# A change to a kernel

A Trainium2 kernel in raw Bass. Each change is traced through the code before it is run; then its result is given, and at the end why.

## The inputs

The reference program's inputs, by name, type and shape:

~~~text
x: float32 [32, 128, 512]
cond_1024: float32 [32, 512]
L0_cond_weight: float32 [512, 512]
L1_cond_Wx: float32 [512, 512]
L1_cond_Wh: float32 [512, 512]
L1_cond_b: float32 [512]
L2_cond_base_layer: float32 [512, 512]
L2_cond_w1: float32 [512, 512]
L2_cond_b1: float32 [512]
L2_cond_w2: float32 [512, 8192]
L2_cond_b2: float32 [8192]
L2_cond_ln_g: float32 [512]
L2_cond_ln_b: float32 [512]
L3_cond_Wx: float32 [512, 2048]
L3_cond_Wh: float32 [512, 2048]
L3_cond_b: float32 [2048]
~~~

## The kernel

This version passes the check below. Parts that the changes do not touch are left out, as marked.

~~~python
import concourse.bass as bass
from concourse import mybir
from contextlib import ExitStack
B, T, D, H, RANK = 32, 128, 512, 512, 8
P = 128
KC = D // P
STEPS = 4
TOK = STEPS * B
TILES = T // STEPS
LAG = 2
GATES = 4
GW = GATES * P
RH = RANK // 2
BH = B // 2
FB = P // KC
ZN = STEPS * BH
RING = 4
TOP = 13
WH3_TOP = 4
LEAST = 2.0 ** -30
X1_SHIFT = 5
X2_SHIFT = 6
Z_SHIFT = 23
X3_TOP = 2
X2_RING = 5
XT_RING = 4
LN_EPS = 1e-5
L0_EPS = 1e-8
def build(nc, xT, condT, cond, w0, wx1, wh1, b1T, base, hw1, hb1T, hw2, hb2, ln_g, ln_b, wx3, wh3, b3, out):
    fp32 = mybir.dt.float32
    fp16 = mybir.dt.float16
    i32 = mybir.dt.int32
    ALU = mybir.AluOpType
    ACT = mybir.ActivationFunctionType
    AX = mybir.AxisListType
    ctx = ExitStack()
    with ctx:
        def sb(name, shape, dt=fp32):
            return ctx.enter_context(nc.sbuf_tensor(name, shape, dt))
        def sem(name):
            return ctx.enter_context(nc.semaphore(name))
        def bank(name):
            return ctx.enter_context(nc.psum_tensor(name, [P, 512], fp32))
# ... lines 44 to 53 left out
        parts16 = big[:].rearrange("p s n -> p (s n)").bitcast(fp16).rearrange("p (s h n) -> p s h n", s=9, h=2)
        def wx3_part(part, k):
            return parts16[:, WX3_PARTS[k], part]
        def wh3_part(part, k):
            return parts16[:, WH3_PARTS[k], part]
        def wx3_staged(k):
            return big[:, WX3_STAGED[k]]
        def wh3_staged(k):
            return big[:, WH3_STAGED[k]]
# ... lines 63 to 74 left out
        rows = sb("rows", [P, 4, D])
# ... lines 76 to 94 left out
        m_part = sb("m_part", [P, XT_RING])
        m_all = sb("m_all", [P, XT_RING])
        m_least = sb("m_least", [P, 3])
        m_exp = sb("m_exp", [P, XT_RING, 3])
        m_scale = sb("m_scale", [P, XT_RING, 3])
        m_shift = sb("m_shift", [P, 3])
        tile_p = sb("tile_p", [P, XT_RING, 2])
        tile_s = sb("tile_s", [P, TILES, 5])
        tile_g = sb("tile_g", [P, TILES, 5])
        tile_un = sb("tile_un", [P, TILES, 3])
        unused = sb("unused", [P, 1])
        d_un = sb("d_un", [P, KC, B])
        x2_ring = sb("x2_ring", [P, X2_RING, KC * TOK])
        x2T = [x2_ring[:, q].rearrange("p (k t b) -> p k t b", k=KC, t=STEPS) for q in range(X2_RING)]
        b2_sb = x2_ring[0:2 * RANK, X2_RING - 1]
        gates_ring = sb("gates_ring", [P, 2, GW])
        gates_sb = [gates_ring[:, q] for q in range(2)]
        unused16 = gates_ring[:].rearrange("p q n -> p (q n)").bitcast(fp16)
        late = sb("late", [P, KC * D])
        x3T = [late[:, TOK * KC * q:TOK * KC * (q + 1)].rearrange("p (k t b) -> p k t b", k=KC, t=STEPS) for q in range(2)]
        kept = late[:, 1024:1024 + P]
        zm = sb("zm", [P, 2, STEPS, BH])
        zm16 = sb("zm16", [P, 2, 2, STEPS * BH], fp16)
        xT_sb = [sb(f"xT_sb{q}", [P, KC, STEPS, B]) for q in range(XT_RING)]
        xsT = sb("xsT", [P, KC, STEPS, B])
        x1T = [sb(f"x1T{q}", [P, KC, STEPS, B]) for q in range(2)]
        xw1T = sb("xw1T", [P, KC, STEPS, B])
        xs16 = sb("xs16", [P, 2, KC, TOK], fp16)
        x1_16 = sb("x1_16", [P, 2, KC, TOK], fp16)
        x2_16 = sb("x2_16", [P, 2, KC, TOK], fp16)
        b3_sb = rows[:, 0]
        x3_16 = [rows[:, 1 + q].bitcast(fp16).rearrange("p (h k n) -> p h k n", h=2, k=KC) for q in range(2)]
        x3_lr = rows[:, 3]
        rnn_half = sb("rnn_half", [P, KC, B])
        rnn_pre = sb("rnn_pre", [P, KC, B])
        newton = sb("newton", [P, KC, B])
        rnn_h16 = sb("rnn_h16", [P, KC, 2, B], fp16)
        cell = sb("cell", [P, P])
        added = sb("added", [P, P])
        cell_tanh = sb("cell_tanh", [P, P])
        lstm_h = sb("lstm_h", [P, P])
        lstm_hT = sb("lstm_hT", [P, KC, B])
        lstm_h16 = sb("lstm_h16", [P, 2, KC, B], fp16)
        folded = x1T[1][:].rearrange("p k t b -> p (k t b)")
        ysq, aeT, hyperT = (x[:].rearrange("p (k b) -> p k b", b=B) for x in (added, cell_tanh, lstm_h))
        var_d, root_d, newton_d = rnn_half[:], rnn_pre[:], newton[:]
        ps_l0 = bank("ps_l0")
# ... lines 142 to 145 left out
        ps_gates = [bank("ps_gates0"), bank("ps_gates1")]
# ... lines 147 to 161 left out
        ld_b3 = sem("ld_b3")
# ... lines 163 to 187 left out
        a_max_ready = sem("a_max_ready")
# ... lines 189 to 210 left out
        tile_s_ready = sem("tile_s_ready")
        tile_g_ready = sem("tile_g_ready")
        tile_un_ready = sem("tile_un_ready")
        xs_ready = sem("xs_ready")
        xs_hi_ready, xs_lo_ready = sem("xs_hi_ready"), sem("xs_lo_ready")
        x1_hi_ready, x1_lo_ready = sem("x1_hi_ready"), sem("x1_lo_ready")
        x2_hi_ready, x2_lo_ready = sem("x2_hi_ready"), sem("x2_lo_ready")
        zm_hi_ready, zm_lo_ready = sem("zm_hi_ready"), sem("zm_lo_ready")
        l0_ps = sem("l0_ps")
        l0_scaled = sem("l0_scaled")
        x1_ready = sem("x1_ready")
        xw1_ps = sem("xw1_ps")
        xw1_ready = sem("xw1_ready")
        z_ready = sem("z_ready")
        zm_ready = sem("zm_ready")
        base_ps, lr_ps = sem("base_ps"), sem("lr_ps")
        lr_ready = sem("lr_ready")
        x3_ready = sem("x3_ready")
        x3_hi_ready, x3_lo_ready = sem("x3_hi_ready"), sem("x3_lo_ready")
        rnn_ps = sem("rnn_ps")
        rnn_half_ready = sem("rnn_half_ready")
        rnn_pre_ready = sem("rnn_pre_ready")
        rnn_h_ready = sem("rnn_h_ready")
        rnn_hi_ready = sem("rnn_hi_ready")
        rnn_lo_ready = sem("rnn_lo_ready")
        x2_ready = sem("x2_ready")
        gates_ps = sem("gates_ps")
        gates_ready = sem("gates_ready")
        gates_acted = sem("gates_acted")
        added_ready = sem("added_ready")
        cell_ready = sem("cell_ready")
        cell_tanh_ready = sem("cell_tanh_ready")
        lstm_h_ready = sem("lstm_h_ready")
        lstm_hT_ready = sem("lstm_hT_ready")
        lstm_hi_ready = sem("lstm_hi_ready")
        lstm_lo_ready = sem("lstm_lo_ready")
        out_ready = sem("out_ready")
        def a_turned(n, half):
            return ps_turned[n][:].rearrange("p (c b) -> p c b", b=B)[:, :, BH * half:BH * half + BH]
        def a_part(a, n, half):
            return a[:, half, 2 * n:2 * n + 2].rearrange("p k c -> p (k c)").rearrange("p (c b) -> p c b", b=BH)
        def by_row(w):
            return w.rearrange("(p k) n -> p k n", k=KC)
        def by_block(x, j):
            return x.rearrange("(f k) j n -> j f k n", k=KC)[j]
        def columns(x):
            return x.rearrange("p (q c) -> p c q", c=KC)
        def loaded_columns(w, oc):
            return w.rearrange("p (k q c) -> p k q c", k=KC, c=KC)[:, :, :, oc]
        def loaded(w):
            return w.rearrange("p (k n) -> p k n", k=KC)
        def flat(w):
            return w.rearrange("p k n -> p (k n)")
        def chunks_of(half):
            return slice(half * KC // 2, (half + 1) * KC // 2)
        def columns_of(half):
            return slice(half * KC * GW // 2, (half + 1) * KC * GW // 2)
        block = ctx.enter_context(nc.Block())
        AHEAD = STEPS * LAG
        def in_l0(i):
            return i + 1 < TILES
        def in_rnn(i):
            return i < TILES
        def in_l2(i):
            return i - LAG + 1 < TILES
        def wait(engine, sem_, value):
            if value > 0:
                engine.wait_ge(sem_, value)
        def x_landed(engine, c):
            engine.wait_ge(ld_x[c % XT_RING], 16 * KC * (c // XT_RING + 1))
        @block.sync
        def _(sp):
            def load_weight(w, slot, landed):
                sp.dma_start(big[:, slot].rearrange("p (k n) -> p k n", k=KC), by_row(w)).then_inc(landed, 16)
            def load_x(c):
                for j in range(KC):
                    sp.dma_start(xT_sb[c % XT_RING][FB * j:FB * j + FB].rearrange("p k t b -> p k (t b)"),
                                 by_block(xT[c].rearrange("p j t b -> p j (t b)"), j)).then_inc(ld_x[c % XT_RING], 16)
            def load_w2(n):
                q, k = n // KC, n % KC
                sp.dma_start(ring[:, n % RING].rearrange("p (j n) -> p j n", j=RH),
                             hw2[q // 2, RH * (q % 2):RH * (q % 2 + 1), P * k:P * k + P].rearrange("j p n -> p j n"))\
                  .then_inc(ld_ring[n % RING], 16)
# ... lines 294 to 311 left out
            for k in range(KC):
# ... lines 313 to 320 left out
                sp.dma_start(wh3_staged(k), by_row(wh3)[:, k]).then_inc(ld_wh3[k], 16)
            sp.dma_start(late[:].rearrange("p (k n) -> p k n", k=KC), by_row(base)).then_inc(ld_base, 16)
            for n in range(2 * RING, 4 * KC):
                sp.wait_ge(w2_used, n - RING + 1)
# ... lines 325 to 327 left out
            for j in range(KC):
                sp.dma_start(b3_sb[B * j:B * j + B], b3[j].partition_broadcast(B)).then_inc(ld_b3, 16)
            sp.wait_ge(x1_ready, 1)
            load_x(XT_RING)
# ... lines 332 to 341 left out
            for q in range(2):
                sp.wait_ge(st_out[q], 16 * KC * TILES // 2)
        @block.gpsimd
        def _(pool):
            MAX = bass.bass_isa.ReduceOp.max
            nc.gpsimd.memset(ident[:], 0.0).then_inc(ident_cleared, 1)
            nc.gpsimd.memset(cell[:], 0.0).then_inc(consts_ready, 1)
            pool.wait_ge(ident_cleared, 1)
            nc.gpsimd.affine_select(out=ident[:], in_=ident[:], compare_op=ALU.not_equal, fill=1.0, base=0,
                                    pattern=[[-1, P]], channel_multiplier=1).then_inc(consts_ready, 1)
            def spread(columns):
                nc.gpsimd.partition_all_reduce(absmax_all[:, columns], absmax[:, columns], P, MAX)\
                  .then_inc(absmax_spread, 1)
            def spread_x(column, n):
                columns = slice(column, column + n)
                nc.gpsimd.partition_all_reduce(m_all[:, columns], m_part[:, columns], P, MAX).then_inc(m_spread, n)
            def xs(c):
                x_landed(pool, c)
                pool.wait_ge(xs_lo_ready, c)
                nc.gpsimd.tensor_tensor(xsT[:], xT_sb[c % XT_RING][:], ysT[:].unsqueeze(2).broadcast_to([P, KC, STEPS, B]),
                                        ALU.mult).then_inc(xs_ready, 1)
# ... lines 363 to 391 left out
        def _(act):
            def high(out_, in_, scale):
                return nc.scalar.activation(out_, in_, ACT.Copy, scale=scale)
            def squares(out_, in_, column):
                return nc.scalar.activation(out_, in_, ACT.Square, accum_out=absmax[:, column:column + 1]).then_inc(sq_ready, 1)
            def unused_squares(in_, column, count):
                act.wait_ge(sq_ready, count)
                squares(unused16, in_, column)
            def w0_high(half):
                act.wait_ge(w0_scale_ready, 1)
                high(w0_hi[:, chunks_of(half)], loaded(big[:, W0_SLOT])[:, chunks_of(half)], s_w0).then_inc(w0_hi_ready, 1)
            def wx1_high(half):
                act.wait_ge(wx1_scale_ready, 1)
                high(wx1_hi[:, chunks_of(half)], loaded(big[:, WX1_SLOT])[:, chunks_of(half)], s_wx1).then_inc(wx1_hi_ready, 1)
            def wh1_high(oc):
                act.wait_ge(wh1_scale_ready, 1)
                high(wh1_hi[:, :, P * oc:P * oc + P], loaded_columns(big[:, WH1_SLOT], oc), s_wh1).then_inc(wh1_hi_ready, 1)
            def xs_high(c):
                act.wait_ge(tile_s_ready, c + 1)
                act.wait_ge(xs_ready, c + 1)
                wait(act, l0_ps, c)
                high(xs16[:, 0], xsT[:].rearrange("p k t b -> p k (t b)"), tile_s[:, c, 0:1]).then_inc(xs_hi_ready, 1)
            def x1_high(c):
                act.wait_ge(x1_ready, c + 1)
                wait(act, xw1_ps, c)
                high(x1_16[:, 0], x1T[c % 2][:].rearrange("p k t b -> p k (t b)"), tile_s[:, c, 1:2])\
                    .then_inc(x1_hi_ready, 1)
            def wx3_squares(k):
                act.wait_ge(ld_wx3[k], 16)
                unused_squares(wx3_staged(k), 8 + k, 3 + k)
            def wh3_squares(k):
                act.wait_ge(ld_wh3[k], 16)
                unused_squares(wh3_staged(k), 12 + k, 3 + KC + k)
            def base_squares():
                act.wait_ge(base_ready, KC)
                unused_squares(late[:], 4, 3 + 2 * KC)
            def wx3_high(k, half):
                if k == 0 and half == 0:
                    act.wait_ge(wx3_scale_ready, 1)
                    act.wait_ge(dsum_parts, 1)
                wait(act, wx3_lo_ready, 2 * k - 1)
                high(wx3_part(0, k)[:, columns_of(half)], wx3_staged(k)[:, columns_of(half)], s_wx3).then_inc(wx3_hi_ready, 1)
            def wh3_high(k, half):
                if k == 0 and half == 0:
                    act.wait_ge(wh3_scale_ready, 1)
                    act.wait_ge(wx3_lo_ready, 2 * KC)
                wait(act, wh3_lo_ready, 2 * k - 1)
                high(wh3_part(0, k)[:, columns_of(half)], wh3_staged(k)[:, columns_of(half)], s_wh3).then_inc(wh3_hi_ready, 1)
            def copy_rows(q):
                act.wait_ge(w2_used, KC * (q + 1))
                nc.scalar.activation(rows[:, q], ps_rows[q][:], ACT.Copy).then_inc(rows_ready, 1)
            def a_high():
                act.wait_ge(a_scale_ready, 1)
                for n in range(2):
                    act.wait_ge(a_ps, n + 1)
                    for half in range(2):
                        high(a_part(a_hi, n, half), a_turned(n, half), s_a).then_inc(a_hi_ready, 1)
            def base_high(half):
                act.wait_ge(base_scale_ready, 1)
                high(base_hi[:, chunks_of(half)], loaded(late[:])[:, chunks_of(half)], s_base).then_inc(base_hi_ready, 1)
            def b_high():
                act.wait_ge(b_scale_ready, 1)
                for half in range(2):
                    act.wait_ge(b_ps, half + 1)
                    high(b_hi[:, half].rearrange("p (q c) -> p q c", q=KC), columns(ps_b[half][:]), s_b).then_inc(b_hi_ready, 1)
            def zm_high(a):
                act.wait_ge(zm_ready, a + 1)
                high(zm16[:, 0], zm[:].rearrange("p h t b -> p h (t b)"), 2.0 ** -Z_SHIFT).then_inc(zm_hi_ready, 1)
            def x2_high(a):
                act.wait_ge(x2_ready, a + 1)
                act.wait_ge(tile_s_ready, a + 1)
                wait(act, base_ps, a)
                high(x2_16[:, 0], x2T[a % X2_RING].rearrange("p k t b -> p k (t b)"), tile_s[:, a, 2:3])\
                    .then_inc(x2_hi_ready, 1)
            def low_rank_share(a):
                act.wait_ge(tile_un_ready, a + 1)
                act.wait_ge(lr_ps, a + 1)
                wait(act, x3_ready, a)
                high(x3_lr, ps_lr[:], tile_un[:, a, 2:3]).then_inc(lr_ready, 1)
            def x3_high(a):
                act.wait_ge(tile_g_ready, 2 * (a + 1))
                act.wait_ge(x3_ready, a + 1)
                high(x3_16[a % 2][:, 0].rearrange("p k n -> p (k n)"), x3T[a % 2].rearrange("p k t b -> p (k t b)"),
                     tile_g[:, a, 0:1]).then_inc(x3_hi_ready, 1)
            def rnn(r):
                i, s = r // STEPS, r % STEPS
                h = x2T[i % X2_RING][:, :, s]
                act.wait_ge(rnn_pre_ready, r + 1)
                if s == 0:
                    wait(act, x2_lo_ready, i - X2_RING + 1)
                nc.scalar.activation(h, rnn_pre[:], ACT.Tanh).then_inc(rnn_h_ready, 1)
                act.wait_ge(rnn_h_ready, r + 1)
                high(rnn_h16[:, :, 0], h, s_h).then_inc(rnn_hi_ready, 1)
            def lstm(t):
                gates = gates_sb[t % 2]
                act.wait_ge(gates_ready, 2 * t + 1)
                nc.scalar.activation(gates[:, 0:2 * P], gates[:, 0:2 * P], ACT.Sigmoid).then_inc(gates_acted, 1)
                act.wait_ge(gates_ready, 2 * t + 2)
                nc.scalar.activation(gates[:, 3 * P:GW], gates[:, 3 * P:GW], ACT.Tanh).then_inc(gates_acted, 1)
                nc.scalar.activation(gates[:, 2 * P:3 * P], gates[:, 2 * P:3 * P], ACT.Sigmoid).then_inc(gates_acted, 1)
                act.wait_ge(cell_ready, t + 1)
                nc.scalar.activation(cell_tanh[:], cell[:], ACT.Tanh).then_inc(cell_tanh_ready, 1)
                following = min((t + 1) // STEPS, TILES - 1)
                act.wait_ge(tile_g_ready, 2 * (following + 1))
                act.wait_ge(lstm_hT_ready, t + 1)
                high(lstm_h16[:, 0], lstm_hT[:], tile_g[:, following, 1:2]).then_inc(lstm_hi_ready, 1)
            for j in range(KC):
                act.dma_start(condT_sb[FB * j:FB * j + FB], by_block(condT, j)).then_inc(ld_cond, 16)
            act.dma_start(ln_rows[:, 0], cond).then_inc(ld_rows, 16)
            act.dma_start(ln_rows[:, 1], ln_g.partition_broadcast(B)).then_inc(ld_rows, 16)
            act.dma_start(ln_rows[:, 2], ln_b.partition_broadcast(B)).then_inc(ld_rows, 16)
            act.dma_start(hb1T_sb[:], hb1T).then_inc(ld_rows, 16)
            act.wait_ge(ln_var_ready, 1)
            nc.scalar.activation(ln_s[:, 1:2], ln_s[:, 0:1], ACT.Sqrt).then_inc(ln_root_ready, 1)
            act.wait_ge(ld_w0, 16)
            squares(big[:, SQ_SLOT], big[:, W0_SLOT], 1)
            act.wait_ge(ld_wx1, 16)
            unused_squares(big[:, WX1_SLOT], 2, 1)
            act.wait_ge(aeT_ps, 1)
            nc.scalar.activation(aeT, ps_z[:, 0:P].rearrange("p (k b) -> p k b", b=B), ACT.Copy).then_inc(aeT_ready, 1)
            act.wait_ge(dsum_parts, 1)
            nc.scalar.activation(folded, ps_x3[:], ACT.Copy).then_inc(dsum_moved, 1)
            act.wait_ge(ld_wh1, 16)
            unused_squares(big[:, WH1_SLOT], 3, 2)
            w0_high(0)
            xs_high(0)
            w0_high(1)
# ... lines 519 to 527 left out
            act.wait_ge(h_scale_ready, 1)
            high(rnn_h16[:, :, 0], condT_sb[:], s_h).then_inc(h0_hi, 1)
            act.wait_ge(u_ready, 1)
            nc.scalar.activation(hyperT, hyperT, ACT.Gelu).then_inc(hyper_ready, 1)
# ... lines 532 to 559 left out
            x2_high(0)
            base_high(0)
            base_high(1)
            rnn(5)
            wx3_high(3, 0)
            wx3_high(3, 1)
            copy_rows(2)
            wh3_high(0, 0)
            rnn(6)
            wh3_high(0, 1)
            zm_high(0)
            wh3_high(1, 0)
            wh3_high(1, 1)
            wh3_high(2, 0)
            copy_rows(3)
            wh3_high(2, 1)
            wh3_high(3, 0)
            nc.scalar.activation(unused[:], s_h, ACT.Sigmoid)
            b_high()
            act.wait_ge(tile_g_ready, 2)
            high(lstm_h16[:, 0], condT_sb[:], tile_g[:, 0, 1:2]).then_inc(lstm_hi_ready, 1)
            wh3_high(3, 1)
            low_rank_share(0)
            x3_high(0)
            rnn(7)
            x2_high(1)
            for i in range(LAG, TILES + LAG):
                a1, c = i - LAG + 1, i + 1
                for s in range(STEPS):
                    t, r = STEPS * (i - LAG) + s, STEPS * i + s
                    lstm(t)
                    if in_rnn(i):
                        rnn(r)
                    if in_l2(i) and s == 0:
                        zm_high(a1)
                    if in_l0(i) and s == 0:
                        xs_high(c)
                    if in_l2(i) and s == 1:
                        low_rank_share(a1)
                        x3_high(a1)
                    if in_l0(i) and s == 2:
                        x1_high(c)
                if in_l2(i + 1):
                    x2_high(a1 + 1)
        @block.vector
        def _(dve):
            links = [0]
            def linked(ins):
                links[0] += 1
                ins.then_inc(dve_set, 1)
                dve.wait_ge(dve_set, links[0])
            def exponents(out_, in_):
                return nc.vector.tensor_scalar(out_.bitcast(i32), in_.bitcast(i32), 0x7F800000, None, ALU.bitwise_and)
            def over_power(out_, in_, top):
                return nc.vector.tensor_scalar(out_.bitcast(i32), in_.bitcast(i32), -1.0, float((127 + 127 + top) << 23),
                                               ALU.mult, ALU.add)
            def half_exponents(x):
                linked(nc.vector.tensor_scalar(x.bitcast(i32), x.bitcast(i32), 0.5, float(127 << 22), ALU.mult, ALU.add))
                linked(exponents(x, x))
            def low(out_, in_, scale, hi):
                return nc.vector.scalar_tensor_tensor(out_, in_, scale, hi, ALU.mult, ALU.subtract)
            def magnitude(column, x):
                return nc.vector.tensor_reduce(absmax[:, column:column + 1], x, AX.X, ALU.max, apply_absolute_value=True)
            def x_magnitude(c, column):
                x_landed(dve, c)
                nc.vector.tensor_reduce(m_part[:, column:column + 1], xT_sb[c % XT_RING][:].rearrange("p k t b -> p (k t b)"),
                                        AX.X, ALU.max, apply_absolute_value=True).then_inc(m_ready, 1)
            def xs(c):
                x_landed(dve, c)
                wait(dve, xs_lo_ready, c)
                nc.vector.tensor_tensor(xsT[:], xT_sb[c % XT_RING][:], ysT[:].unsqueeze(2).broadcast_to([P, KC, STEPS, B]),
                                        ALU.mult).then_inc(xs_ready, 1)
# ... lines 632 to 647 left out
            def tile_undo(c, n, column):
                cols = slice(column, column + n)
                dve.wait_ge(tile_s_ready, c + n)
                linked(nc.vector.tensor_tensor(tile_p[:, cols], tile_s[:, c:c + n, 0:2],
                                               scales[:, 1:3].unsqueeze(1).broadcast_to([P, n, 2]), ALU.mult))
                linked(over_power(tile_s[:, c:c + n, 3:5], tile_p[:, cols], 0))
            def w0_low(half):
                dve.wait_ge(w0_hi_ready, half + 1)
                low(flat(w0_lo[:, chunks_of(half)]), flat(loaded(big[:, W0_SLOT])[:, chunks_of(half)]), s_w0,
                    flat(w0_hi[:, chunks_of(half)])).then_inc(w0_lo_ready, 1)
            def wx1_low(half):
                dve.wait_ge(wx1_hi_ready, half + 1)
                low(flat(wx1_lo[:, chunks_of(half)]), flat(loaded(big[:, WX1_SLOT])[:, chunks_of(half)]), s_wx1,
                    flat(wx1_hi[:, chunks_of(half)])).then_inc(wx1_lo_ready, 1)
            def wh1_low(oc):
                dve.wait_ge(wh1_hi_ready, oc + 1)
                low(wh1_lo[:, :, P * oc:P * oc + P], loaded_columns(big[:, WH1_SLOT], oc), s_wh1,
                    wh1_hi[:, :, P * oc:P * oc + P]).then_inc(wh1_lo_ready, 1)
            def xs_low(c):
                dve.wait_ge(xs_hi_ready, c + 1)
                low(xs16[:, 1], xsT[:].rearrange("p k t b -> p k (t b)"), tile_s[:, c, 0:1], xs16[:, 0])\
                    .then_inc(xs_lo_ready, 1)
            def x1(c):
                linked(nc.vector.tensor_scalar(d_un[:], dT[:], tile_s[:, c, 3:4], None, ALU.mult))
                wait(dve, x2_ready, c - 1)
                dve.wait_ge(l0_ps, c + 1)
                nc.vector.tensor_tensor(x1T[c % 2][:], ps_l0[:].rearrange("p (k t b) -> p k t b", t=STEPS, b=B),
                                        d_un[:].unsqueeze(2).broadcast_to([P, KC, STEPS, B]), ALU.mult)\
                  .then_inc(l0_scaled, 1)
                dve.wait_ge(l0_scaled, c + 1)
                nc.vector.tensor_tensor(x1T[c % 2][:], x1T[c % 2][:], xT_sb[c % XT_RING][:], ALU.add).then_inc(x1_ready, 1)
            def x1_low(c):
                dve.wait_ge(x1_hi_ready, c + 1)
                low(x1_16[:, 1], x1T[c % 2][:].rearrange("p k t b -> p k (t b)"), tile_s[:, c, 1:2], x1_16[:, 0])\
                    .then_inc(x1_lo_ready, 1)
            def xw1(c):
                dve.wait_ge(xw1_ps, c + 1)
                nc.vector.scalar_tensor_tensor(xw1T[:].rearrange("p k t b -> p k (t b)"),
                                               ps_l1[:].rearrange("p (k n) -> p k n", k=KC), tile_s[:, c, 4:5],
                                               b1T_sb[:].unsqueeze(2).broadcast_to([P, KC, TOK]), ALU.mult, ALU.add)\
                  .then_inc(xw1_ready, 1)
            def rnn_sums(r):
# ... lines 690 to 694 left out
                nc.vector.scalar_tensor_tensor(rnn_half[:], sums[:, :, 1], un_rnn[:], xw1T[:, :, s],
                                               ALU.mult, ALU.add).then_inc(rnn_half_ready, 1)
                dve.wait_ge(rnn_half_ready, r + 1)
                nc.vector.scalar_tensor_tensor(rnn_pre[:], sums[:, :, 0], un_rnn[:], rnn_half[:],
                                               ALU.mult, ALU.add).then_inc(rnn_pre_ready, 1)
            def rnn_out(r):
                i, s = r // STEPS, r % STEPS
                dve.wait_ge(rnn_hi_ready, r + 1)
                nc.vector.scalar_tensor_tensor(rnn_h16[:, :, 1], x2T[i % X2_RING][:, :, s], s_h, rnn_h16[:, :, 0],
                                               ALU.mult, ALU.subtract).then_inc(rnn_lo_ready, 1)
            def x2(i):
                dve.wait_ge(rnn_lo_ready, STEPS * (i + 1))
                nc.vector.tensor_tensor(x2T[i % X2_RING], x2T[i % X2_RING], x1T[i % 2][:], ALU.add).then_inc(x2_ready, 1)
            def l3_scale(n, columns, top):
                linked(nc.vector.tensor_reduce(l3_exps[:, n:n + 1], absmax_all[:, columns], AX.X, ALU.max))
                linked(nc.vector.tensor_scalar(l3_exps[:, n:n + 1], l3_exps[:, n:n + 1], LEAST ** 2, None, ALU.max))
                linked(exponents(l3_exps[:, n:n + 1], l3_exps[:, n:n + 1]))
                half_exponents(l3_exps[:, n:n + 1])
                return over_power(l3_scales[:, n:n + 1], l3_exps[:, n:n + 1], top)
            def wx3_scale():
                dve.wait_ge(absmax_spread, 5)
                l3_scale(0, slice(8, 12), TOP).then_inc(wx3_scale_ready, 1)
            def wx3_low(k, half):
                dve.wait_ge(wx3_hi_ready, 2 * k + half + 1)
                if half == 0:
                    wait(dve, wx3_lo_ready, 2 * k)
                low(wx3_part(1, k)[:, columns_of(half)], wx3_staged(k)[:, columns_of(half)], s_wx3,
                    wx3_part(0, k)[:, columns_of(half)]).then_inc(wx3_lo_ready, 1)
            def wh3_scale():
                dve.wait_ge(absmax_spread, 7)
                l3_scale(1, slice(12, 16), WH3_TOP).then_inc(wh3_scale_ready, 1)
                dve.wait_ge(wh3_scale_ready, 1)
                dve.wait_ge(wx3_scale_ready, 1)
# ... lines 728 to 732 left out
            def wh3_low(k, half):
                dve.wait_ge(wh3_hi_ready, 2 * k + half + 1)
                if half == 0:
                    wait(dve, wh3_lo_ready, 2 * k)
                low(wh3_part(1, k)[:, columns_of(half)], wh3_staged(k)[:, columns_of(half)], s_wh3,
                    wh3_part(0, k)[:, columns_of(half)]).then_inc(wh3_lo_ready, 1)
            def a_magnitude():
                dve.wait_ge(rows_ready, 2)
                magnitude(6, a_rows.rearrange("p h n -> p (h n)")).then_inc(a_max_ready, 1)
            def a_scale():
                dve.wait_ge(absmax_spread, 6)
                linked(nc.vector.tensor_scalar(exps[:, 6:7], absmax_all[:, 6:7], LEAST, None, ALU.max))
                nc.vector.tensor_scalar(bounds[:, 1:2], exps[:, 6:7], float(D * RANK), None, ALU.mult)
                linked(exponents(exps[:, 6:7], exps[:, 6:7]))
                over_power(s_a, exps[:, 6:7], TOP).then_inc(a_scale_ready, 1)
            def a_low():
                for n in range(2):
                    dve.wait_ge(a_hi_ready, 2 * n + 2)
                    for half in range(2):
                        low(a_part(a_lo, n, half), a_turned(n, half), s_a, a_part(a_hi, n, half)).then_inc(a_lo_ready, 1)
            def base_diagonal():
                dve.wait_ge(ld_base, 16)
                for k in range(KC):
                    own = columns(late[:, D * k:D * k + D])[:, k]
                    nc.vector.scalar_tensor_tensor(own, ident[:], 2.0, own, ALU.mult, ALU.add).then_inc(base_ready, 1)
            def base_scale():
                dve.wait_ge(absmax_spread, 8)
# ... lines 760 to 764 left out
            def base_low(half):
                dve.wait_ge(base_hi_ready, half + 1)
                low(flat(base_lo[:, chunks_of(half)]), flat(loaded(late[:])[:, chunks_of(half)]), s_base,
                    flat(base_hi[:, chunks_of(half)])).then_inc(base_lo_ready, 1)
            def b_magnitude(q):
                dve.wait_ge(rows_ready, q + 1)
                magnitude(14 + q, rows[:, q]).then_inc(b_max_ready, 1)
            def b_scale():
                dve.wait_ge(absmax_spread, 9)
                linked(nc.vector.tensor_reduce(exps[:, 5:6], absmax_all[:, 16:18], AX.X, ALU.max))
                linked(nc.vector.tensor_scalar(exps[:, 8:9], exps[:, 5:6], LEAST, None, ALU.max))
                linked(exponents(exps[:, 8:9], exps[:, 8:9]))
                over_power(s_b, exps[:, 8:9], TOP).then_inc(b_scale_ready, 1)
# ... lines 778 to 787 left out
            def gate_scales(a):
                nc.vector.tensor_scalar(tile_g[:, a, 0:1], tile_s[:, a, 2:3], q_scale[:, 1:2], x3_cap[:], ALU.mult, ALU.min)\
                  .then_inc(tile_g_ready, 1)
                nc.vector.tensor_tensor(tile_g[:, a, 3:5], tile_s[:, a, 2:3].broadcast_to([P, 2]), sum_link[:], ALU.mult)
                dve.wait_ge(tile_g_ready, 2 * a + 1)
                nc.vector.tensor_tensor(tile_g[:, a, 1:3], tile_g[:, a, 0:1].broadcast_to([P, 2]), link[:], ALU.mult)\
                  .then_inc(tile_g_ready, 1)
                dve.wait_ge(tile_g_ready, 2 * a + 2)
                over_power(tile_un[:, a], tile_g[:, a, 2:5], 0).then_inc(tile_un_ready, 1)
            def b_low():
                for half in range(2):
                    dve.wait_ge(b_hi_ready, half + 1)
                    low(b_lo[:, half].rearrange("p (q c) -> p q c", q=KC), columns(ps_b[half][:]), s_b,
                        b_hi[:, half].rearrange("p (q c) -> p q c", q=KC))\
                        .then_inc(b_lo_ready, 1)
            def x2_low(a):
                dve.wait_ge(x2_hi_ready, a + 1)
                low(x2_16[:, 1], x2T[a % X2_RING].rearrange("p k t b -> p k (t b)"), tile_s[:, a, 2:3], x2_16[:, 0])\
                    .then_inc(x2_lo_ready, 1)
            def mask_z(a):
                dve.wait_ge(z_ready, a + 1)
                nc.vector.tensor_tensor(zm[:].rearrange("p h t b -> p (h t) b"),
                                        ps_z[:, 0:TOK].rearrange("p (n b) -> p n b", b=BH),
                                        same_b[:].unsqueeze(1).broadcast_to([P, 2 * STEPS, BH]), ALU.mult)\
                  .then_inc(zm_ready, 1)
            def zm_low(a):
                dve.wait_ge(zm_hi_ready, a + 1)
                low(zm16[:, 1], zm[:].rearrange("p h t b -> p h (t b)"), 2.0 ** -Z_SHIFT, zm16[:, 0]).then_inc(zm_lo_ready, 1)
            def x3(a):
                x3_flat = x3T[a % 2].rearrange("p k t b -> p (k t b)")
                dve.wait_ge(tile_un_ready, a + 1)
                wait(dve, st_out[a % 2], 16 * KC * (a // 2))
                dve.wait_ge(base_ps, a + 1)
                dve.wait_ge(lr_ready, a + 1)
                nc.vector.scalar_tensor_tensor(x3_flat, ps_x3[:], tile_un[:, a, 1:2], x3_lr, ALU.mult, ALU.add)\
                  .then_inc(x3_ready, 1)
                dve.wait_ge(x3_hi_ready, a + 1)
                low(x3_16[a % 2][:, 1].rearrange("p k n -> p (k n)"), x3_flat, tile_g[:, a, 0:1],
                    x3_16[a % 2][:, 0].rearrange("p k n -> p (k n)")).then_inc(x3_lo_ready, 1)
            def lstm_gates(t):
                a, gates = t // STEPS, gates_sb[t % 2]
                dve.wait_ge(gates_ps, t + 1)
                dve.wait_ge(tile_un_ready, a + 1)
                for half in (slice(0, 2 * P), slice(2 * P, GW)):
                    nc.vector.scalar_tensor_tensor(gates[:, half], ps_gates[t % 2][:, half], tile_un[:, a, 0:1],
                                                   b3_sb[:, half], ALU.mult, ALU.add).then_inc(gates_ready, 1)
                dve.wait_ge(gates_acted, 3 * t + 2)
                nc.vector.tensor_tensor(kept, gates[:, P:2 * P], cell[:], ALU.mult)
                nc.vector.tensor_tensor(added[:], gates[:, 0:P], gates[:, 3 * P:GW], ALU.mult).then_inc(added_ready, 1)
                dve.wait_ge(added_ready, t + 1)
                nc.vector.tensor_tensor(cell[:], kept, added[:], ALU.add).then_inc(cell_ready, 1)
                dve.wait_ge(gates_acted, 3 * t + 3)
                dve.wait_ge(cell_tanh_ready, t + 1)
                nc.vector.tensor_tensor(lstm_h[:], gates[:, 2 * P:3 * P], cell_tanh[:], ALU.mult).then_inc(lstm_h_ready, 1)
                dve.wait_ge(lstm_h_ready, t + 1)
                nc.vector.transpose(lstm_hT[:], columns(lstm_h[:])).then_inc(lstm_hT_ready, 1)
            def lstm_out(t):
                a, s = t // STEPS, t % STEPS
                following = min((t + 1) // STEPS, TILES - 1)
                dve.wait_ge(lstm_hi_ready, t + 2)
                nc.vector.scalar_tensor_tensor(lstm_h16[:, 1], lstm_hT[:], tile_g[:, following, 1:2], lstm_h16[:, 0],
                                               ALU.mult, ALU.subtract).then_inc(lstm_lo_ready, 1)
                nc.vector.tensor_tensor(x3T[a % 2][:, :, s], lstm_hT[:], x3T[a % 2][:, :, s], ALU.add).then_inc(out_ready, 1)
            nc.vector.memset(m_least[:, 0:2], LEAST)
            nc.vector.memset(m_least[:, 2:3], 1.0)
            nc.vector.memset(m_shift[:, 1:2], 2.0 ** -X1_SHIFT)
            nc.vector.memset(m_shift[:, 2:3], 2.0 ** -X2_SHIFT)
            dve.wait_ge(consts_ready, 2)
            nc.vector.tensor_reduce(fold[:], ident[:].rearrange("p (k b) -> p b k", b=B), AX.X, ALU.add).then_inc(folds_ready, 1)
            nc.vector.tensor_reduce(same_b[:], ident[:].rearrange("p (g b) -> p b g", b=BH), AX.X, ALU.add)\
              .then_inc(folds_ready, 1)
            nc.vector.tensor_copy(half_ident[:].rearrange("p h (j b) -> p h j b", j=RH),
                                  ident[:].rearrange("p (j h b) -> p h j b", j=RH, h=2)).then_inc(folds_ready, 1)
            dve.wait_ge(ld_cond, 16 * KC)
            nc.vector.tensor_scalar(ysT[:], condT_sb[:], float(D) ** -0.5, None, ALU.mult).then_inc(ys_ready, 1)
            magnitude(0, condT_sb[:].rearrange("p k b -> p (k b)")).then_inc(cond_max_ready, 1)
            dve.wait_ge(ys_ready, 1)
            nc.vector.tensor_tensor(ysq, ysT[:], ysT[:], ALU.mult).then_inc(ys_ready, 1)
            dve.wait_ge(ld_rows, 64)
            linked(nc.vector.bn_stats(stats, ln_rows[:, 0]))
            linked(nc.vector.bn_aggr(moments, stats))
            nc.vector.tensor_scalar(ln_s[:, 0:1], moments[:, 1:2], LN_EPS, None, ALU.add).then_inc(ln_var_ready, 1)
            x_magnitude(0, 0)
            dve.wait_ge(ln_root_ready, 1)
            linked(nc.vector.reciprocal(ln_s[:, 1:2], ln_s[:, 1:2]))
            linked(nc.vector.tensor_tensor(ln_s[:, 2:3], ln_s[:, 1:2], ln_s[:, 1:2], ALU.mult))
            linked(nc.vector.tensor_tensor(ln_s[:, 2:3], ln_s[:, 2:3], ln_s[:, 0:1], ALU.mult))
            linked(nc.vector.tensor_scalar(ln_s[:, 2:3], ln_s[:, 2:3], -0.5, 1.5, ALU.mult, ALU.add))
            linked(nc.vector.tensor_tensor(ln_s[:, 3:4], ln_s[:, 2:3], ln_s[:, 1:2], ALU.mult))
            linked(nc.vector.tensor_scalar(ae, ln_rows[:, 0], moments[:, 0:1], ln_s[:, 3:4], ALU.subtract, ALU.mult))
            linked(nc.vector.tensor_tensor(ae, ae, ln_rows[:, 1], ALU.mult))
            nc.vector.tensor_tensor(ae, ae, ln_rows[:, 2], ALU.add).then_inc(ae_ready, 1)
            xs(0)
            weight_scale(1, 1, w0_scale_ready)
# ... lines 882 to 903 left out
            nc.vector.tensor_tensor(hyperT, ps_l1[:, 0:P].rearrange("p (k b) -> p k b", b=B),
                                    hb1T_sb[:].unsqueeze(2).broadcast_to([P, KC, B]), ALU.add).then_inc(u_ready, 1)
            wx1_low(0)
            wx1_low(1)
# ... lines 908 to 973 left out
            zm_low(0)
            wh3_low(1, 0)
            rnn_sums(7)
            wh3_low(1, 1)
            xw1(2)
            b_magnitude(3)
            wh3_low(2, 0)
            b_scale()
            x3_bound()
            gate_scales(0)
            b_low()
            wh3_low(2, 1)
            dve.wait_ge(lstm_hi_ready, 1)
            low(lstm_h16[:, 1], condT_sb[:], tile_g[:, 0, 1:2], lstm_h16[:, 0]).then_inc(lstm_lo_ready, 1)
            wh3_low(3, 0)
            x3(0)
            wh3_low(3, 1)
            rnn_out(7)
            x2(1)
            x2_low(1)
            gate_scales(1)
            dve.wait_ge(ld_b3, 16 * KC)
            dve.wait_ge(sq_ready, 4 + 2 * KC)
            for i in range(LAG, TILES + LAG):
                a1, c = i - LAG + 1, i + 1
                for s in range(STEPS):
                    t, r = STEPS * (i - LAG) + s, STEPS * i + s
                    lstm_gates(t)
                    if in_rnn(i):
                        rnn_sums(r)
                    lstm_out(t)
                    if in_rnn(i):
                        rnn_out(r)
                    if in_rnn(i) and s == STEPS - 1:
                        x2(i)
                    if in_l2(i) and s == 0:
                        mask_z(a1)
                        zm_low(a1)
                    if in_l0(i) and s == 0:
                        xs_low(c)
                    if i + 2 < TILES and s == 1:
                        dve.wait_ge(m_spread, i + 2)
                        x_magnitude(i + 2, 0)
                    if in_l2(i) and s == 1:
                        x3(a1)
                    if i + 2 < TILES and s == 2:
                        tile_scales(i + 2, 1, 0)
                        tile_undo(i + 2, 1, 0)
# ... lines 1022 to 1031 left out
        def _(pe):
            def folded_parts(psum, xT_, w):
                for k in range(KC):
                    last = nc.tensor.matmul(psum[B * k:B * k + B, :], xT_[:, k], w[:, k], start=True, stop=True,
                                            tile_position=(0, B * k))
                return last
            def unfolded(psum, chunk):
                for k in range(KC):
                    last = nc.tensor.matmul(psum[:, B * k:B * k + B], chunk(k), fold[:], start=True, stop=True)
                return last
# ... lines 1042 to 1076 left out
            def split_product(psum, w_parts, x_parts):
                (w_hi, w_lo), (x_hi, x_lo) = w_parts, x_parts
                triples = [(w, x) for ws, xs_ in ((w_hi, x_hi), (w_hi, x_lo), (w_lo, x_hi)) for w, x in zip(ws, xs_)]
                for n, (w, x) in enumerate(triples):
                    last = nc.tensor.matmul(psum, w, x, start=(n == 0), stop=(n == len(triples) - 1))
                return last
            def chunks(w, oc):
                return [columns(w[:, k])[:, oc] for k in range(KC)]
            def dense(psum, w_hi, w_lo, x16, outs):
                for oc in outs:
                    last = split_product(psum[:, TOK * oc:TOK * oc + TOK], (chunks(w_hi, oc), chunks(w_lo, oc)),
                                         [[x16[:, part, k] for k in range(KC)] for part in range(2)])
                return last
            def of_half(x, half):
                return x.rearrange("p (t b) -> p t b", t=STEPS)[:, :, BH * half:BH * half + BH]
            def l0(c):
                pe.wait_ge(xs_lo_ready, c + 1)
                wait(pe, l0_scaled, c)
                dense(ps_l0, w0_hi, w0_lo, xs16, range(KC)).then_inc(l0_ps, 1)
            def l1(c):
                pe.wait_ge(x1_lo_ready, c + 1)
                wait(pe, xw1_ready, c)
                dense(ps_l1, wx1_hi, wx1_lo, x1_16, range(KC)).then_inc(xw1_ps, 1)
            def z(a):
                pe.wait_ge(x2_lo_ready, a + 1)
                wait(pe, zm_ready, a)
                for half in range(2):
                    last = split_product(ps_z[:, ZN * half:ZN * half + ZN],
                                         [[w[:, half, k] for k in range(KC)] for w in (a_hi, a_lo)],
                                         [[of_half(x2_16[:, part, k], half) for k in range(KC)] for part in range(2)])
                last.then_inc(z_ready, 1)
            def x3_base(a, outs):
                if outs[0] == 0:
                    wait(pe, x3_ready, a)
                last = dense(ps_x3, base_hi, base_lo, x2_16, outs)
                if outs[-1] == KC - 1:
                    last.then_inc(base_ps, 1)
            def x3_low_rank(a):
                pe.wait_ge(zm_lo_ready, a + 1)
                wait(pe, lr_ready, a)
                for oc in range(KC):
                    for half in range(2):
                        last = split_product(of_half(ps_lr[:, TOK * oc:TOK * oc + TOK], half),
                                             [[w[:, half, P * oc:P * oc + P]] for w in (b_hi, b_lo)],
                                             [[zm16[:, part, half]] for part in range(2)])
                last.then_inc(lr_ps, 1)
            def gates_x(t):
                x16, at = x3_16[t // STEPS % 2], B * (t % STEPS)
                if t % STEPS == 0:
                    pe.wait_ge(x3_lo_ready, t // STEPS + 1)
                wait(pe, gates_ready, 2 * (t - 1))
                for n, (part, w_part) in enumerate(((0, 0), (0, 1), (1, 0))):
                    for k in range(KC):
                        for j in range(KC):
                            nc.tensor.matmul(ps_gates[t % 2][B * j:B * j + B, :], x16[:, part, k, at:at + B],
                                             wx3_part(w_part, k)[:, GW * j:GW * j + GW], start=(n == 0 and k == 0), stop=False,
                                             tile_position=(0, B * j))
            def gates_h(t, parts, final):
                for part, w_part in parts:
                    for k in range(KC):
                        for j in range(KC):
                            last = nc.tensor.matmul(ps_gates[t % 2][B * j:B * j + B, :], lstm_h16[:, part, k],
                                                    wh3_part(w_part, k)[:, GW * j:GW * j + GW], start=False,
                                                    stop=(final and k == KC - 1), tile_position=(0, B * j))
                return last
            def lstm(t):
                pe.wait_ge(lstm_hi_ready, t + 1)
                gates_h(t, ((0, 0), (0, 1)), False)
                pe.wait_ge(lstm_lo_ready, t + 1)
                gates_h(t, ((1, 0),), True).then_inc(gates_ps, 1)
            def rnn(r):
                wait(pe, rnn_lo_ready, r)
                for oc in range(KC):
                    at = 2 * B * oc
                    for k in range(KC):
                        nc.tensor.matmul(ps_rnn[:, at:at + 2 * B], wh1_hi[:, k, P * oc:P * oc + P],
                                         rnn_h16[:, k].rearrange("p h b -> p (h b)"), start=(k == 0), stop=False)
                    for k in range(KC):
                        last = nc.tensor.matmul(ps_rnn[:, at:at + B], wh1_lo[:, k, P * oc:P * oc + P], rnn_h16[:, k, 0],
                                                start=False, stop=(k == KC - 1))
                last.then_inc(rnn_ps, 1)
            pe.wait_ge(consts_ready, 2)
# ... lines 1159 to 1166 left out
            pe.wait_ge(dsum_moved, 1)
            unfolded(ps_rnn, lambda k: columns(folded)[:, k]).then_inc(dsum_ready, 1)
            pe.wait_ge(ld_w1, 16)
            pe.wait_ge(aeT_ready, 1)
# ... lines 1171 to 1237 left out
def kernel(**inputs):
# ... lines 1239 to 1243 left out
    def gates_by_chunk(w):
        return w.reshape(-1, GATES, KC, P).transpose(0, 2, 1, 3).reshape(w.shape[0] if w.ndim > 1 else KC, -1)
# ... lines 1246 to 1261 left out
    for name, v in arrays.items():
        v = np.ascontiguousarray(v)
        fed[f"in_{name}"] = v
        args.append(nc.dram_tensor(f"in_{name}", v.shape, mybir.dt.from_np(v.dtype), kind="ExternalInput").ap())
    out = nc.dram_tensor("outT", (TILES, P, KC, STEPS, B), mybir.dt.float32, kind="ExternalOutput").ap()
# ... lines 1267 to 1271 left out
~~~

## The check

Each version is built for the chip and then run in the instruction-level simulator with its race detector on. The run must end, and the outputs must be finite and agree with the reference within bounds. A version can fail by a data race, a semaphore race, a deadlock, NaN or inf, wrong values, a read of memory that it has not written, or a refusal by the build. The simulator fills memory that was never written with NaN and refuses most reads of bytes that still belong to an earlier tile.

## Change 1, to the kernel above

~~~diff
--- before.py
+++ after.py
@@ -113,6 +113,7 @@
         late = sb("late", [P, KC * D])
         x3T = [late[:, TOK * KC * q:TOK * KC * (q + 1)].rearrange("p (k t b) -> p k t b", k=KC, t=STEPS) for q in range(2)]
         kept = late[:, 1024:1024 + P]
+        lstm_hs = late[:, 1024 + P:1024 + P + P // 2].bitcast(fp16)
         zm = sb("zm", [P, 2, STEPS, BH])
         zm16 = sb("zm16", [P, 2, 2, STEPS * BH], fp16)
         xT_sb = [sb(f"xT_sb{q}", [P, KC, STEPS, B]) for q in range(XT_RING)]
@@ -235,12 +236,12 @@
         rnn_lo_ready = sem("rnn_lo_ready")
         x2_ready = sem("x2_ready")
         gates_ps = sem("gates_ps")
-        gates_ready = sem("gates_ready")
+        gates_seeded = sem("gates_seeded")
         gates_acted = sem("gates_acted")
         added_ready = sem("added_ready")
         cell_ready = sem("cell_ready")
         cell_tanh_ready = sem("cell_tanh_ready")
-        lstm_h_ready = sem("lstm_h_ready")
+        lstm_hs_ready, lstm_h_ready = sem("lstm_hs_ready"), sem("lstm_h_ready")
         lstm_hT_ready = sem("lstm_hT_ready")
         lstm_hi_ready = sem("lstm_hi_ready")
         lstm_lo_ready = sem("lstm_lo_ready")
@@ -482,19 +483,22 @@
                 nc.scalar.activation(h, rnn_pre[:], ACT.Tanh).then_inc(rnn_h_ready, 1)
                 act.wait_ge(rnn_h_ready, r + 1)
                 high(rnn_h16[:, :, 0], h, s_h).then_inc(rnn_hi_ready, 1)
+            def gates_seed(t):
+                a = t // STEPS
+                act.wait_ge(tile_g_ready, 2 * (a + 1))
+                wait(act, gates_acted, 3 * (t - 1))
+                high(ps_gates[t % 2][:], b3_sb, tile_g[:, a, 2:3]).then_inc(gates_seeded, 1)
             def lstm(t):
-                gates = gates_sb[t % 2]
-                act.wait_ge(gates_ready, 2 * t + 1)
-                nc.scalar.activation(gates[:, 0:2 * P], gates[:, 0:2 * P], ACT.Sigmoid).then_inc(gates_acted, 1)
-                act.wait_ge(gates_ready, 2 * t + 2)
-                nc.scalar.activation(gates[:, 3 * P:GW], gates[:, 3 * P:GW], ACT.Tanh).then_inc(gates_acted, 1)
-                nc.scalar.activation(gates[:, 2 * P:3 * P], gates[:, 2 * P:3 * P], ACT.Sigmoid).then_inc(gates_acted, 1)
+                gates, sums, un = gates_sb[t % 2], ps_gates[t % 2], tile_un[:, t // STEPS, 0:1]
+                act.wait_ge(tile_un_ready, t // STEPS + 1)
+                act.wait_ge(gates_ps, t + 1)
+                nc.scalar.activation(gates[:, 0:2 * P], sums[:, 0:2 * P], ACT.Sigmoid, scale=un).then_inc(gates_acted, 1)
+                nc.scalar.activation(gates[:, 3 * P:GW], sums[:, 3 * P:GW], ACT.Tanh, scale=un).then_inc(gates_acted, 1)
+                nc.scalar.activation(gates[:, 2 * P:3 * P], sums[:, 2 * P:3 * P], ACT.Sigmoid, scale=un).then_inc(gates_acted, 1)
                 act.wait_ge(cell_ready, t + 1)
                 nc.scalar.activation(cell_tanh[:], cell[:], ACT.Tanh).then_inc(cell_tanh_ready, 1)
-                following = min((t + 1) // STEPS, TILES - 1)
-                act.wait_ge(tile_g_ready, 2 * (following + 1))
-                act.wait_ge(lstm_hT_ready, t + 1)
-                high(lstm_h16[:, 0], lstm_hT[:], tile_g[:, following, 1:2]).then_inc(lstm_hi_ready, 1)
+                if t + 2 < T:
+                    gates_seed(t + 2)
             for j in range(KC):
                 act.dma_start(condT_sb[FB * j:FB * j + FB], by_block(condT, j)).then_inc(ld_cond, 16)
             act.dma_start(ln_rows[:, 0], cond).then_inc(ld_rows, 16)
@@ -578,7 +582,10 @@
             b_high()
             act.wait_ge(tile_g_ready, 2)
             high(lstm_h16[:, 0], condT_sb[:], tile_g[:, 0, 1:2]).then_inc(lstm_hi_ready, 1)
+            gates_seed(1)
             wh3_high(3, 1)
+            act.wait_ge(ld_b3, 16 * KC)
+            gates_seed(0)
             low_rank_share(0)
             x3_high(0)
             rnn(7)
@@ -825,19 +832,21 @@
                 low(x3_16[a % 2][:, 1].rearrange("p k n -> p (k n)"), x3_flat, tile_g[:, a, 0:1],
                     x3_16[a % 2][:, 0].rearrange("p k n -> p (k n)")).then_inc(x3_lo_ready, 1)
             def lstm_gates(t):
-                a, gates = t // STEPS, gates_sb[t % 2]
-                dve.wait_ge(gates_ps, t + 1)
-                dve.wait_ge(tile_un_ready, a + 1)
-                for half in (slice(0, 2 * P), slice(2 * P, GW)):
-                    nc.vector.scalar_tensor_tensor(gates[:, half], ps_gates[t % 2][:, half], tile_un[:, a, 0:1],
-                                                   b3_sb[:, half], ALU.mult, ALU.add).then_inc(gates_ready, 1)
+                gates = gates_sb[t % 2]
+                dve.wait_ge(gates_acted, 3 * t + 1)
+                nc.vector.tensor_tensor(kept, gates[:, P:2 * P], cell[:], ALU.mult)
                 dve.wait_ge(gates_acted, 3 * t + 2)
-                nc.vector.tensor_tensor(kept, gates[:, P:2 * P], cell[:], ALU.mult)
                 nc.vector.tensor_tensor(added[:], gates[:, 0:P], gates[:, 3 * P:GW], ALU.mult).then_inc(added_ready, 1)
                 dve.wait_ge(added_ready, t + 1)
                 nc.vector.tensor_tensor(cell[:], kept, added[:], ALU.add).then_inc(cell_ready, 1)
+                following = min((t + 1) // STEPS, TILES - 1)
+                dve.wait_ge(tile_g_ready, 2 * (following + 1))
                 dve.wait_ge(gates_acted, 3 * t + 3)
                 dve.wait_ge(cell_tanh_ready, t + 1)
+                nc.vector.scalar_tensor_tensor(lstm_hs, gates[:, 2 * P:3 * P], tile_g[:, following, 1:2], cell_tanh[:],
+                                               ALU.mult, ALU.mult).then_inc(lstm_hs_ready, 1)
+                dve.wait_ge(lstm_hs_ready, t + 1)
+                nc.vector.transpose(lstm_h16[:, 0], columns(lstm_hs)).then_inc(lstm_hi_ready, 1)
                 nc.vector.tensor_tensor(lstm_h[:], gates[:, 2 * P:3 * P], cell_tanh[:], ALU.mult).then_inc(lstm_h_ready, 1)
                 dve.wait_ge(lstm_h_ready, t + 1)
                 nc.vector.transpose(lstm_hT[:], columns(lstm_h[:])).then_inc(lstm_hT_ready, 1)
@@ -845,6 +854,7 @@
                 a, s = t // STEPS, t % STEPS
                 following = min((t + 1) // STEPS, TILES - 1)
                 dve.wait_ge(lstm_hi_ready, t + 2)
+                dve.wait_ge(lstm_hT_ready, t + 1)
                 nc.vector.scalar_tensor_tensor(lstm_h16[:, 1], lstm_hT[:], tile_g[:, following, 1:2], lstm_h16[:, 0],
                                                ALU.mult, ALU.subtract).then_inc(lstm_lo_ready, 1)
                 nc.vector.tensor_tensor(x3T[a % 2][:, :, s], lstm_hT[:], x3T[a % 2][:, :, s], ALU.add).then_inc(out_ready, 1)
@@ -992,7 +1002,6 @@
             x2(1)
             x2_low(1)
             gate_scales(1)
-            dve.wait_ge(ld_b3, 16 * KC)
             dve.wait_ge(sq_ready, 4 + 2 * KC)
             for i in range(LAG, TILES + LAG):
                 a1, c = i - LAG + 1, i + 1
@@ -1124,12 +1133,12 @@
                 x16, at = x3_16[t // STEPS % 2], B * (t % STEPS)
                 if t % STEPS == 0:
                     pe.wait_ge(x3_lo_ready, t // STEPS + 1)
-                wait(pe, gates_ready, 2 * (t - 1))
+                pe.wait_ge(gates_seeded, t + 1)
                 for n, (part, w_part) in enumerate(((0, 0), (0, 1), (1, 0))):
                     for k in range(KC):
                         for j in range(KC):
                             nc.tensor.matmul(ps_gates[t % 2][B * j:B * j + B, :], x16[:, part, k, at:at + B],
-                                             wx3_part(w_part, k)[:, GW * j:GW * j + GW], start=(n == 0 and k == 0), stop=False,
+                                             wx3_part(w_part, k)[:, GW * j:GW * j + GW], start=False, stop=False,
                                              tile_position=(0, B * j))
             def gates_h(t, parts, final):
                 for part, w_part in parts:
~~~

### Trace

1. Hunks in order.
- `lstm_hs`: new fp16 view of `late`, fp32 columns 1152 to 1215, 128 halves.
- Semaphores: `gates_ready` goes; `gates_seeded` and `lstm_hs_ready` come.
- ACT: new `gates_seed(t)` writes `ps_gates[t % 2]` from `b3_sb`; `lstm` reads PSUM directly with `scale=un`; the `lstm_hi_ready` producer leaves ACT; `gates_seed(t + 2)` ends each trip.
- ACT prologue: `gates_seed(1)`, then `wh3_high(3, 1)`, then `act.wait_ge(ld_b3, 16 * KC)`, then `gates_seed(0)`.
- DVE `lstm_gates`: no PSUM read; `kept` waits 3t+1; new scaled product into `lstm_hs`, transposed into `lstm_h16[:, 0]`.
- DVE `lstm_out`: gains a wait on `lstm_hT_ready`.
- DVE prologue: loses `dve.wait_ge(ld_b3, 16 * KC)`.
- PE `gates_x`: waits `gates_seeded`; every matmul gets `start=False`.

2. `lstm_hs` bytes. `x3T` takes `late` columns 0 to 1023, `kept` 1024 to 1151, `lstm_hs` 1152 to 1215; 2048 columns exist, so there is no overlap. The base weights lay there earlier; `kept` shares that region, and `base_low` on DVE runs after `base_high` through `base_hi_ready`. The first write of `lstm_hs` comes at t=0 inside the DVE loop, behind those reads in the queue and behind the waits of the loop. Closed.

3. Does the handover of `lstm_hi_ready` from ACT to DVE race? The first increment is ACT's, from `condT_sb`. DVE executes `dve.wait_ge(lstm_hi_ready, 1)` in its prologue, before its own first increment at t=0, which makes 2. `lstm_out(0)` waits for 2, PE `lstm(1)` waits for 2. At t=127 the value is 129 and `lstm_out(127)` waits 129. The two producers are ordered by that prologue wait.

4. Overwriting `lstm_h16[:, 0]` at trip t: PE reads it in `gates_h(t, ...)`, which ends with `gates_ps` t+1. ACT waits `gates_ps` t+1, increments `gates_acted`, and DVE waits 3t+3 before `lstm_hs`. The order is transitive. The DVE reading of it in `lstm_out(t-1)` is followed by `lstm_lo_ready`, on which PE `lstm(t)` waits, so that reader is finished as well. The write to `lstm_h16[:, 1]` has the same cover.

5. The DVE chain within a trip: `lstm_hs` is read by the transpose after `dve.wait_ge(lstm_hs_ready, t + 1)`; `lstm_hT` is read in `lstm_out` after the added wait on `lstm_hT_ready`; `lstm_h16[:, 0]` after `lstm_hi_ready` t+2. `gates[:, P:2 * P]` is complete at 3t+1, the Tanh quarter at 3t+2, the last Sigmoid at 3t+3, matching the order of the three increments on ACT. These same-engine reads all carry waits, as the Trainium skill's VectorE page requires for a read after a write. Operands: the fp16 transpose has the [P, 4, 32] shape of the fp32 one, all in SBUF.

6. Loop seeds. At trip t ACT issues `gates_seed(t + 2)` into bank t%2, waiting `gates_acted` 3(t+1), which its three activations of trip t have raised. PE `gates_x(t+2)` waits `gates_seeded` t+3. Prologue seeds count 1 and 2; trip 0 makes 3, and `gates_x(2)` needs 3. The last seed is for t=127 at trip 125, total 128; `gates_x(127)` needs 128. PE cannot still be writing the bank, because ACT had `gates_ps` t+1. PE writes and ACT reads of one bank are thereby serial.

7. Could a loop seed deadlock on `tile_g_ready`? At t=4j+2 it needs tile j+1, in iteration i=j+2, where a1=j+1. DVE `x3(a1)` at s==1 already waits `tile_un_ready` a1+1, produced by `gate_scales(a1)`, so that call stands earlier in the DVE order. For j=0, `gate_scales(1)` is in the prologue. At t=125, tile 31 was already needed by an earlier trip. No cycle shows.

8. Prologue count order: `gates_seed(1)` raises the count to 1 and `gates_seed(0)` to 2. PE `gates_x(0)` waits only for 1. The question is whether it can start on bank 0 before `gates_seed(0)`. `gates_x(0)` first waits `x3_lo_ready` 1, which needs DVE `x3(0)`, hence `x3_hi_ready` and `lr_ready`, from `x3_high(0)` and `low_rank_share(0)`. Both follow `gates_seed(0)` in ACT's strict FIFO, with activations finishing in that order. The wait of 1 alone is too weak, but this chain covers bank 0.

9. Who writes `b3_sb` before `gates_seed(1)` reads it? The writer is `sp.dma_start(b3_sb[B * j:B * j + B], ...).then_inc(ld_b3, 16)`, four DMAs, total 64. Before the change, the only printed wait was DVE's `dve.wait_ge(ld_b3, 16 * KC)` ahead of the loop. Now ACT has one, but it stands after `gates_seed(1)` and `wh3_high(3, 1)`.

10. Might another wait ahead of `gates_seed(1)` carry that order? Its own waits are `tile_g_ready` 2 and nothing for `gates_acted` (3·0). The nearest preceding ACT waits are `tile_g_ready` 2, `b_scale_ready`, `b_ps` and `wh3_lo_ready`. `tile_g_ready` 2 comes from DVE `gate_scales(0)`, which the old DVE wait on `ld_b3` followed, so DVE had not observed the load there. SP issues the load and moves on to `sp.wait_ge(x1_ready, 1)` and `load_x(XT_RING)`; the Trainium skill's DMA page says completion is not FIFO per issuing engine, and only the full semaphore count shows that the data landed. None of these ACT waits is on a later load either.

11. The consequence is therefore an ACT read of `rows[:, 0]` with no ordering against four DMA writes to the same bytes. `rows[:, 0]` also held `copy_rows(0)` data, so a late load would seed old row values into bank 1. Left-out ACT lines 532 to 559 could hold a wait, but the diff adds none there and the printed wait comes only afterwards.

12. A second concern: with `start=False` throughout, the seed is added only where the written bits are set, since the Trainium skill's PSUM page states that ScalarE writes do not touch the bits. What matmuls last left in `ps_gates0` and `ps_gates1` lies in left-out lines, and the diff adds no matmul to set them. After trip t the bits are all set, because `gates_h` writes all 512 columns in four quadrants; only the first use of each bank is open. If clear, the seed is lost and values are wrong.

13. Weighing: the unordered read in steps 9 to 11 is shown by printed lines and exists on every schedule; the bits question is open and would show later, as wrong values. The forecast is a data race between the `b3_sb` loads and the read in `gates_seed(1)`, reported at that activation.

Verdict before the run: it fails with a data race (chance of passing: 10 in 100).

### Result

The version failed with a data race.

~~~text
RaceCondition: Single-core race (core 0)
READ(rows) without proper synchronization with prior op WRITE(rows) that updates ld_b3 to 16, but this READ only waited on ld_b3 >= 0. The prior op is SDMA packets on HWDGE queue of SP (qSPDynamicHW) engines 0,1,2,3,4,5,6,7,8,9,10,11,12,13,14,15 (#50 on engine 0).
Prior Instruction I-120 :  SP DMACopy wait:S[a_max_ready]>=1 out=[dt.float32@rows_set:[[2048, 32], [1, 512]]] in=[dt.float32@in_b3_set:[[0, 32], [1, 512]]] queue=qSPDynamicHW mode=Copy oob_is_err=True cce_op=AluOpType.bypass single_packet=False ant_dge_precooked=True  update:S[ld_b3]+=16
Current Instruction I-813 : ACT Activation wait:S[tile_g_ready]>=2 out=[dt.float32@ps_gates1_set:[[512, 128], [1, 512]]] in=[dt.float32@rows_set:[[2048, 128], [1, 512]], 0, dt.float32@tile_g_set+2:[[160, 128], [1, 1]], 0] func=ActivationFunctionType.Copy  update:S[gates_seeded]++1
~~~

## Trying a fix

Steps 9 to 11 found it: I-813 is `gates_seed(1)`, reading `rows` as `b3_sb` with `ld_b3 >= 0` observed; I-120 is one of its four loads. A repair needs count 64 before both seeds. Placing both before `x3_high(0)` also matches bank and count order.

~~~diff
--- before.py
+++ after.py
@@ -583,9 +583,9 @@
             act.wait_ge(tile_g_ready, 2)
             high(lstm_h16[:, 0], condT_sb[:], tile_g[:, 0, 1:2]).then_inc(lstm_hi_ready, 1)
-            gates_seed(1)
             wh3_high(3, 1)
+            low_rank_share(0)
             act.wait_ge(ld_b3, 16 * KC)
             gates_seed(0)
-            low_rank_share(0)
+            gates_seed(1)
             x3_high(0)
             rnn(7)
~~~

The full load count now precedes both reads, and count 1 means bank 0 and count 2 bank 1. `gates_x(0)` still needs `x3_high(0)`, so the move closes no cycle: the loads need only `a_max_ready`. The later place likely also follows setup readers of the gate banks. The main remaining risk is step 12: bits left clear by left-out matmuls would lose the first seeds and give wrong values. Chance of passing: 64 in 100.

The patched version stopped with an error in the simulator.

~~~text
RuntimeError: I-9092: start=False matmul into ps_gates0 outside an open accumulation group in that PSUM bank (none started, already stopped, or the data belongs to another group): missing start=True?
~~~

### A second try, on top of the first

The first fault is gone: no race on `rows` is reported, and one that it hid now shows. The message names a `start=False` matmul into `ps_gates0` with no open group. `gates_x(t)` now opens none, since the change replaced `start=(n == 0 and k == 0)` by `start=False`, while the final `gates_h` closes with `stop=True`. ScalarE writes neither open a group nor, as the Trainium skill's PSUM page states, set written bits. Restoring the old flag alone would overwrite the seed. The seed can enter through the PE: ACT writes scaled `b3_sb` to the idle `gates_sb[t % 2]`, and identity matmuls with `start=True` carry it into each quadrant. That buffer adds two waits: `lstm_h_ready` for the last DVE reader, and `sq_ready` for `unused16`, its earlier view.

~~~diff
--- before.py
+++ after.py
@@ -488,5 +488,6 @@
                 act.wait_ge(tile_g_ready, 2 * (a + 1))
                 wait(act, gates_acted, 3 * (t - 1))
-                high(ps_gates[t % 2][:], b3_sb, tile_g[:, a, 2:3]).then_inc(gates_seeded, 1)
+                wait(act, lstm_h_ready, t - 1)
+                high(gates_sb[t % 2], b3_sb, tile_g[:, a, 2:3]).then_inc(gates_seeded, 1)
             def lstm(t):
                 gates, sums, un = gates_sb[t % 2], ps_gates[t % 2], tile_un[:, t // STEPS, 0:1]
@@ -586,4 +587,5 @@
             low_rank_share(0)
             act.wait_ge(ld_b3, 16 * KC)
+            act.wait_ge(sq_ready, 4 + 2 * KC)
             gates_seed(0)
             gates_seed(1)
@@ -1135,4 +1137,7 @@
                     pe.wait_ge(x3_lo_ready, t // STEPS + 1)
                 pe.wait_ge(gates_seeded, t + 1)
+                for j in range(KC):
+                    nc.tensor.matmul(ps_gates[t % 2][B * j:B * j + B, :], ident[:, B * j:B * j + B], gates_sb[t % 2],
+                                     start=True, stop=False, tile_position=(0, B * j))
                 for n, (part, w_part) in enumerate(((0, 0), (0, 1), (1, 0))):
                     for k in range(KC):
~~~

Each quadrant now gets one opening matmul over all 512 columns, so later products add to the bias whatever the bits were. ACT overwrites the seed only after `gates_ps`, and the next seed waits for trip t's `lstm_h_ready`, a point no later than the kernel's old `lstm_hT_ready` wait, so no cycle is added. Risks are the fp32 matmul opening an fp16 group, and a second hidden fault in the new fp16 transpose or its rounding. Chance of passing: 73 in 100.

The patched version passed the check.

The check passed; the patched version was not run on a chip. The patch cures the unordered read and the missing opening matmul. It gives up seeding PSUM directly from ACT: each trip adds four matmuls, and ACT waits for `lstm_h_ready`. The first try's "the loads need only `a_max_ready`" is false: SP earlier passes `sp.wait_ge(w2_used, n - RING + 1)`. Its word on setup readers guesses at left-out lines. Neither the seed order nor the `sq_ready` wait was tested alone.

## Why change 1 failed

Two rules decide the case. The first is the one that step 10 takes from the Trainium skill's DMA page: only the full increment shows that the data has landed. Before the change the one printed reader of `b3_sb` was the DVE, behind `dve.wait_ge(ld_b3, 16 * KC)`. A chip has no other printed order here, so a late load would put old bytes into bank 1. Whether it would be late was not run.

The second is about the sums. The simulator refuses this kernel's `start=False` matmuls outside an open group, as the message puts it, and a ScalarE write opens none. The Trainium skill's PSUM page adds that on the chip such a write leaves the written bits alone, so a seed other than 0 must go through the PE or be added after the sums are read out. Before the change `gates_x` opened each group with `start=(n == 0 and k == 0)`, and the DVE added the bias afterwards. Where earlier matmuls left the bits set, as after a full trip, a chip would add to the ScalarE seed; the first use of each bank rests on left-out lines.

The trace in hindsight. The forecast of a data race was right, and steps 9 and 10 decided it. Step 11 left open a wait in the left-out ACT lines; the message settles that there was none. Its remark about `copy_rows(0)` data rests on left-out calls. Step 12 looked at the right lines, but it and step 13 expected wrong values if the bits were clear. The simulator instead stopped at a matmul with no open group. What the left-out matmuls leave in the bits stays open, and the patched version no longer depends on it. It keeps the scaled fp16 transpose of steps 2 to 5, so the simulator accepts that.

To carry over. When a read of DMA-loaded data moves to another engine, check that a wait for the full count, by this engine or by one that it has waited on since, stands before its first read, including the prologue call issued ahead of the others. When a seed other than 0 is to be part of a sum, check also that a matmul with `start=True` carries it into PSUM or that it is added after the sum is read out.
